# A change to a kernel

A Trainium2 kernel in raw Bass. Each change is traced through the code before it is run; then its result is given, and at the end why.

## The inputs

The reference program's inputs, by name, type and shape:

~~~text
L0_attn_a_x: float32 [4, 256, 256]
L0_attn_a_Wq: float32 [256, 256]
L0_attn_a_bq: float32 [256]
L0_attn_a_Wl: float32 [256, 128]
L0_attn_a_bl: float32 [128]
L0_attn_a_Wk: float32 [128, 256]
L0_attn_a_bk: float32 [256]
L0_attn_a_Wv: float32 [128, 256]
L0_attn_a_bv: float32 [256]
L0_attn_a_Wq2kv: float32 [16, 64]
L0_attn_a_Wkv2h: float32 [64, 16]
L0_attn_a_bkv2h: float32 [16]
L0_attn_a_Wo: float32 [256, 256]
L0_attn_a_bo: float32 [256]
L0_attn_b_wq: float32 [256, 256]
L0_attn_b_wk: float32 [256, 256]
L0_attn_b_wv: float32 [256, 256]
L0_attn_b_wo: float32 [256, 256]
L0_attn_b_inv_freq: float32 [8]
L0_ffn_Wg: float32 [8, 256]
L0_ffn_W1: float32 [896, 256]
L0_ffn_W2: float32 [256, 896]
L0_ffn_W3: float32 [896, 256]
L0_ffn_A1: float32 [8, 32, 256]
L0_ffn_B1: float32 [8, 896, 32]
L0_ffn_A2: float32 [8, 32, 896]
L0_ffn_B2: float32 [8, 256, 32]
L0_ffn_A3: float32 [8, 32, 256]
L0_ffn_B3: float32 [8, 896, 32]
L1_attn_a_Wq: float32 [192, 256]
L1_attn_a_Wk: float32 [192, 256]
L1_attn_a_Wv: float32 [384, 256]
L1_attn_a_Wb: float32 [6, 256]
L1_attn_a_Wa: float32 [6, 256]
L1_attn_a_A_log: float32 [6]
L1_attn_a_dt_bias: float32 [6]
L1_attn_a_conv_wq: float32 [192, 4]
L1_attn_a_conv_wk: float32 [192, 4]
L1_attn_a_conv_wv: float32 [384, 4]
L1_attn_a_Wg: float32 [384, 256]
L1_attn_a_norm_w: float32 [64]
L1_attn_a_Wo: float32 [256, 384]
L1_attn_b_Wqkv_w: float32 [288, 256]
L1_attn_b_Wqkv_b: float32 [288]
L1_attn_b_out_w: float32 [256, 256]
L1_attn_b_out_b: float32 [256]
L1_ffn_proj1: float32 [1024, 256]
L1_ffn_proj1_bias: float32 [1024]
L1_ffn_proj2: float32 [256, 1024]
L1_ffn_proj2_bias: float32 [256]
L1_ffn_gate_w: float32 [256, 8]
~~~

## The kernel

This version passes the check below. Parts that the changes do not touch are left out, as marked.

~~~python
from contextlib import ExitStack
import concourse.bass as bass
from concourse import mybir
F32 = mybir.dt.float32
BF16 = mybir.dt.bfloat16
U32 = mybir.dt.uint32
ALU = mybir.AluOpType
ACT = mybir.ActivationFunctionType
AX = mybir.AxisListType
P = 128
B, T, D = 4, 256, 256
S = 2
NT = T // P
KD = D // P
BANKS, BANK = 8, 512
NEG = -1.0e30
NH, HD = 16, 16
HP = 4
NB = 4
NU = NH // NB
QG = P // HD
QTL = NH // QG
SCB = 3
PW = 32
HW = 3 * P
F, E, R, TOPK = 896, 8, 32, 2
# ... lines 27 to 36 left out
BASE = 16
# ... lines 38 to 48 left out
        self.last = [b - BANKS for b in range(BANKS)]
# ... lines 50 to 58 left out
    def claim(self, key, fills=1):
        b = self.run.pop(0) if self.run else min(self.lane, key=lambda b: self.last[b])
        self.last[b] = self.n
        self.n += 1
        before = self.uses[b]
        self.uses[b] += 1
        self.at[key] = (b, self.fills[b], before + 1)
        self.fills[b] += fills
        return b, before
    def bank(self, key):
        return self.at[key][0]
    def filled(self, key, fill=1):
# ... lines 71 to 73 left out
def hybrid_kernel(nc, x_in, masks, packs, where, out):
    with ExitStack() as ctx:
# ... lines 76 to 89 left out
        identb = sb("identb", [P, P], BF16)
        negb = sb("negb", [P, P], BF16)
# ... lines 92 to 99 left out
        X = [sb(f"X{s}", [P, NT, D]) for s in range(B)]
# ... lines 101 to 106 left out
        PR = 2
        mats = sb("mats", [P, 4, NB * HW])
        negmax = alternate(lambda s: sb(f"negmax{s}", [P, PR, NT, NB]))
# ... lines 110 to 125 left out
        kT, vT, QT, KpT, latT, pvs, prob, probT, ctxn, ctxT = ([] for _ in range(10))
# ... lines 127 to 156 left out
        rot, rtmp, bV, prod, sc, pw = [], [], [], [], [], []
# ... lines 158 to 191 left out
        NM = GH * NT
# ... lines 193 to 220 left out
        banks = ctx.enter_context(nc.psum_tensor("bank", [P, BANKS * BANK], F32))
        bank = [banks[:, b * BANK:(b + 1) * BANK] for b in range(BANKS)]
# ... lines 223 to 230 left out
        def nth(s, per, n):
            return s // S * per + n
        full = [sem(f"full{b}") for b in range(BANKS)]
# ... lines 234 to 241 left out
        max_ready = each("max_ready")
        pvs_ready = each("pvs_ready")
# ... lines 244 to 274 left out
        ring = Ring()
        def psum(key, *shape):
            v = bank[ring.bank(key)]
            n = 1
            for d in shape:
                n *= d
            v = v[:, 0:n]
            if len(shape) > 1:
                names = "abcd"[:len(shape)]
                v = v.rearrange("p (" + " ".join(names) + ") -> p " + " ".join(names),
                                **{names[i]: shape[i] for i in range(len(shape))})
            return v
        def wait_full(eng, key, fill=1):
            eng.wait_ge(full[ring.bank(key)], ring.filled(key, fill))
        def wait_drained(eng, key):
            eng.wait_ge(drained[ring.bank(key)], ring.drained(key))
        def claim(pe, key, fills=1):
            b, before = ring.claim(key, fills)
            if before:
                pe.wait_ge(drained[b], before)
            return bank[b]
        def drain_of(key):
            return drained[ring.bank(key)]
        def weights_out(eng, k, s, u, b):
            key = ("pT", k, s, u, b)
            wait_full(eng, key)
            if u:
                wait_full(eng, ("pv", k, s, u - 1))
            dst = probT[s][:, b * BANK:(b + 1) * BANK]
            if eng is nc.scalar:
                ins = eng.activation(dst, psum(key, BANK), ACT.Copy)
            else:
                ins = eng.tensor_copy(dst, psum(key, BANK))
            ins.then_inc(drain_of(key), 1)
        SILUS = [im for m in range(FT + 2) for im in ((0, m), (1, m - 2)) if 0 <= im[1] < FT]
        def silu_at(i, m):
            return SILUS.index((i, m))
        def bcast(ap, n):
            return ap.unsqueeze(ap.ndim if hasattr(ap, "ndim") else len(ap.shape)).broadcast_to(list(ap.shape) + [n])
        def half_blocks(v, l, odd):
            return v.rearrange("p m (n two w) -> p m n two w", two=2, w=1 << l)[:, :, :, odd, :]
        def qk_pairs(s, a, hh):
            n = hh.stop - hh.start
            return (rot[s][:, a, hh, :].unsqueeze(2).broadcast_to([P, n, NH, HD]),
                    rot[s][:, a, NH:2 * NH, :].unsqueeze(1).broadcast_to([P, n, NH, HD]))
        def pv_pairs(s, a, hh):
# ... lines 321 to 327 stand in the diff
                return dict(x_first=range(0, 4), down=range(0, 4), down_sum=range(4, 6)).get(name, late)
            if not halves[0]:
                return range(BANKS)
            if s % 2 == 0:
                return range(0, 3)
            return dict(values=range(3, 4), scores=range(4, 8), weights=range(4, 8)).get(name, range(3, 8))
        def program(stage):
            def ffn_in(k, s, *pieces):
                return [("ffn_in", k, (s, i)) for i in pieces]
            def half_(k, s, a):
                return [("ffn_half", k, (s, a))] + [("ffn_out", k, s)] * a
            halves[0] = False
# ... lines 340 to 348 left out
            stream(stage, units(0, 0) + units(0, 1),
                   {5: [("out_in", 0, 0)], 6: [("out_proj", 0, 0), ("norm_x", 1, 0)], 7: [("norm_t", 1, 0)]})
            for other in (("router", 0, 0), ("out_in", 0, 1), ("spread_t", 0, 0), ("top_exp", 0, 0),
                          ("out_proj", 0, 1), ("spread", 0, 0), ("gates", 0, 0), ("norm_x", 1, 1)):
                stage(*other)
            experts(stage, 0, 0, {1: [("norm_t", 1, 1)], 2: [("angles", 0, 0)], 3: [("router", 0, 1), ("top_exp", 0, 1), ("gates", 0, 1)],
                                  5: [("spread_t", 0, 1)], 6: [("spread", 0, 1)]})
# ... lines 356 to 363 left out
            for other in (("out_in", 1, b), ("kv_fold", 0, c), ("out_proj", 1, b), ("norm_x", 7, b)):
# ... lines 365 to 367 left out
            for other in (("out_in", 0, c), ("norm_t", 0, d), ("out_proj", 0, c), ("latent", 0, d),
                          ("norm_x", 1, c), ("kv", 0, d), ("norm_t", 1, c), ("kv_fold", 0, d), ("router", 0, c)):
                stage(*other)
            halves[0] = True
            for other in (("scores", 0, (d, 0)), ("weights", 0, (d, 0)), ("spread_t", 0, c), ("top_exp", 0, c),
                          ("values", 0, (d, 0)), ("scores", 0, (d, 1)), ("spread", 0, c), ("values_t", 0, (d, 0)),
                          ("gates", 0, c)):
                stage(*other)
            experts(stage, 0, c, {"f1": [("weights", 0, (d, 1))],
                                  "f2": [("values", 0, (d, 1)), ("scores", 0, (d, 2))],
                                  2: [("values_t", 0, (d, 1))], "f3": [("weights", 0, (d, 2))],
                                  3: [("values", 0, (d, 2)), ("scores", 0, (d, 3))],
                                  "f4": [("values_t", 0, (d, 2))], 4: [("weights", 0, (d, 3))],
                                  "f5": [("values", 0, (d, 3))], 5: [("values_t", 0, (d, 3))],
                                  6: [("out_in", 0, d)], 7: [("out_proj", 0, d), ("norm_x", 1, d)],
                                  "down00": [("norm_t", 1, d), ("router", 0, d), ("top_exp", 0, d), ("gates", 0, d)],
                                  "down01": [("spread_t", 0, d)], "down10": [("spread", 0, d)]})
            halves[0] = False
# ... lines 386 to 390 left out
            for other in [("out_in", 1, d)] + half_(1, c, 0) + [("out_proj", 1, d), ("norm_x", 7, d)] + \
                    half_(1, c, 1) + [("norm_t", 7, d)] + ffn_in(1, d, 0, 1, 2, 3) + half_(1, d, 0) + half_(1, d, 1):
                stage(*other)
        def border(stage, a, b):
# ... lines 395 to 400 left out
            for other in [("out_in", 1, a), ("ffn_in", 0, (b, 3)), ("out_proj", 1, a), ("norm_x", 7, a),
# ... lines 402 to 405 left out
        def middle(stage, a, b):
            weave[0] = True
            stage("x_first", 0, (b, 0))
# ... lines 409 to 411 left out
            stage("router", 1, a)
            stage("lora", 0, b)
            stage("spread_t", 1, a)
            stage("top_exp", 1, a)
            stage("spread", 1, a)
            stage("x_first", 1, (a, 0))
# ... lines 418 to 420 left out
            stage("router", 1, b)
            stage("lora", 1, a)
            stage("spread_t", 1, b)
            stage("top_exp", 1, b)
            stage("spread", 1, b)
            weave[0] = False
            stage("x_first", 1, (b, 0))
# ... lines 428 to 457 left out
        def chain(stage, s, beside):
            for l in range(FIRST, LEVELS):
# ... lines 460 to 462 left out
                for b in beside.get(l, ()):
                    stage(*b)
        def token_heads(s):
            pieces = [("head_scores", 0, (s, a, h)) for a in range(NT) for h in range(HP)] \
                + [("head_mix", 0, (s, a, h)) for a in range(NT) for h in range(HP)]
            beside = {"f1": [("norm_t", 2, s)], 1: [("heads_in", 0, s)]}
            slots = [1, "f2", 2, 2, "f3", 3, "f4", 4, 4, "f5", 5, 5, "f6", 6, 6, 7]
            for slot, piece in zip(slots, pieces):
                beside.setdefault(slot, []).append(piece)
            beside["down10"] = [("head_out_t", 0, s), ("head_out", 0, s), ("norm_x", 3, s)]
            beside["down11"] = [("norm_t", 3, s)]
            return beside
        def experts(stage, k, s, beside):
            def others(slot):
                for b in beside.get(slot, ()):
                    stage(*b)
            for m in range(FT + 2):
                if m < FT and (m or (k == 0 and s % 2 == 0)):
                    stage("x_first", k, (s, m))
# ... lines 482 to 484 left out
                if weave[0] and m >= 4:
                    summing[0] = True
# ... lines 487 to 493 left out
            summing[0] = False
            stage("lora_t", k, s)
        def units(k, s):
            return [(k, s, u) for u in range(NU)]
        def stream(stage, todo, beside):
            def others(i):
                for b in beside.get(i, ()):
                    stage(*b)
            def unit(name, i):
                k, s, u = todo[i]
                stage(name, k, (s, u))
# ... lines 505 to 520 stand in the diff
        block = ctx.enter_context(nc.Block())
        @block.sync
        def _(sp):
            for s in range(B):
                if s == S:
                    sp.wait_ge(loaded[1], 16)
                    for g in range(2, len(packs)):
                        sp.dma_start(pk[g][:, :], packs[g]).then_inc(loaded[g], 16)
                sp.dma_start(X[s][:, :, :], x_in[s].rearrange("(a p) d -> p a d", p=P)).then_inc(x_loaded[s], 16)
            for s in range(B):
# ... lines 531 to 534 left out
        def _(pe):
            def mm(o, l, r, start, stop=True):
                return pe.matmul(o, l, r, start=start, stop=stop, skip_group_check=True)
            ones4 = identb[:, :].unsqueeze(1).broadcast_to([P, BANK // P, P])
            def warm(o, n):
                for _ in range(n):
                    mm(o.rearrange("p (c t) -> p c t", c=BANK // P), identb[:, :], ones4, True)
            def transposes(key, src, n, idle=0, ready=None):
                o = claim(pe, key)
                warm(o, idle)
# ... lines 545 to 550 left out
            def group(o, pairs, start=True):
                for i, (l, r) in enumerate(pairs):
                    last = mm(o, l, r, start and i == 0, i == len(pairs) - 1)
# ... lines 554 to 558 left out
            def proj(key, s, weights, tiles, per, k=KD):
                for i in range(0, tiles, per):
                    o = claim(pe, key + (i // per,))
                    for j in range(i, min(i + per, tiles)):
                        last = group(o[:, (j - i) * T:(j - i + 1) * T],
                                     [(weights(c, j), XnT[s][:, c, :]) for c in range(k)])
# ... lines 565 to 606 left out
                last.then_inc(full[ring.bank(("vp", 1, s))], 1)
            def scores(k, su):
                s, u = su
                if (k, s, u) == (0, 0, 0):
                    pe.wait_ge(const_ready, 6)
                if u == 0:
                    wait_drained(pe, ("q", k, s, 0))
                    wait_drained(pe, ("kp", k, s))
                    wait_drained(pe, ("vp", k, s))
# ... lines 616 to 632 stand in the diff
                    o = claim(pe, ("pT", k, s, u, b))
                    for c in range(4 * b, 4 * b + 4):
                        if c % 3 == 0:
                            wait_drained(pe, ("sc", k, s, u, c // 3))
                        last = pe.transpose(o[:, (c - 4 * b) * P:(c - 4 * b + 1) * P],
                                            prob[s][:, u % PR, c * P:(c + 1) * P], ident)
                    last.then_inc(full[ring.bank(("pT", k, s, u, b))], 1)
# ... lines 640 to 646 stand in the diff
                for j in range(NB):
                    mm(o[32 * j:32 * j + 32, 0:T], Vp[s][:, 0, j, :], pt[:, j * HW:j * HW + T], True, False)
                for j in range(NB):
                    last = mm(o[32 * j:32 * j + 32, P:T], Vp[s][:, 1, j, :], pt[:, j * HW + T:(j + 1) * HW], False)
                last.then_inc(full[ring.bank(("pv", k, s, u))], 1)
            def values_t(k, su):
                s, u = su
                o = bank[ring.bank(("pv", k, s, u))]
                pe.wait_ge(pvs_ready[s], nth(s, 2 * NU, k * NU + u + 1))
                for a in range(NT):
                    last = pe.transpose(o[:, T + a * P:T + (a + 1) * P], pvs[s][:, u % PR, a * P:(a + 1) * P], ident)
                last.then_inc(full[ring.bank(("pv", k, s, u))], 1)
            def out_in(k, s):
                pe.wait_ge(ctx_ready[s], nth(s, 2, k + 1))
                transposes(("ctxT", k, s), lambda t, a: ctxn[s][:, a, t * P:(t + 1) * P], KD)
            def out_proj(k, s):
# ... lines 663 to 672 left out
            def router(k, s):
# ... lines 674 to 685 left out
            def spread_t(k, s):
# ... lines 687 to 693 left out
            def spread(k, s):
# ... lines 695 to 697 left out
                for i in range(2):
                    o = claim(pe, ("ex", r, i))
                    for t in range(KER):
                        last = mm(o[:, t * T:(t + 1) * T], ex[:, i, t * P:(t + 1) * P], onehotT[s][:, :], True)
                    last.then_inc(full[ring.bank(("ex", r, i))], 1)
            def x_first(k, sm):
# ... lines 704 to 708 left out
                for n, (wt, bt) in enumerate(((w1, b1), (w3_, b3))):
                    group_ = [(wt[:, c, c0], XnT[s][:, c, :]) for c in range(KD)]
                    for c, (l, q) in enumerate(group_):
                        mm(o[:, n * T:(n + 1) * T], l, q, n + c == 0, False)
# ... lines 713 to 727 left out
            def down(k, sia):
# ... lines 729 to 734 left out
                for m in range(FT):
                    if i == 1 and a == 0:
                        wait_drained(pe, ("x", r, m))
                    last = mm(o[:, :], x2T[s][:, i, m, a * P:(a + 1) * P], wd[:, m, :], m == 0, m == FT - 1)
# ... lines 739 to 818 left out
            def delta_decay(_, s):
# ... lines 820 to 823 left out
                mm(o[:, GH:2 * GH], w("low_strict"), gl[:, 0, :], True).then_inc(full[ring.bank(("gd", s))], 1)
# ... lines 825 to 844 left out
            def delta_mats(_, s):
                for name, right in (("A", KbT), ("PT", QTt)):
# ... lines 847 to 853 left out
                    for b in range(4):
                        o = bank[ring.bank((name, s, b))]
                        r0 = slice(32 * b, 32 * b + 32)
# ... lines 857 to 908 left out
            def delta_u(_, s):
# ... lines 910 to 919 left out
                for h in range(GH):
                    r0 = 32 * (h % 4)
# ... lines 922 to 924 left out
            def delta_s(_, s):
# ... lines 926 to 928 left out
                for h in range(GH):
                    r0 = 32 * (h % 4)
# ... lines 931 to 934 left out
            def delta_v(_, sb_):
                s, lo, hi = sb_
                wait_drained(pe, ("S1", s))
                wait_drained(pe, ("Uk", s))
                for b in range(lo, hi):
                    o = claim(pe, ("U1", s, b))
                    warm(o, 2)
                    r0 = slice(32 * b, 32 * b + 32)
                    for t in range(2 if b < 2 else 1):
                        h = b + 4 * t
                        last = group(o[:, t * DV:(t + 1) * DV],
                                     [(Wms[:, h, 1, :], bv[s][:, 1, h * DV:(h + 1) * DV]),
                                      (Ukns[s][r0, t, :], S1s[s][r0, t, :])])
                    last.then_inc(full[ring.bank(("U1", s, b))], 1)
            def delta_o(_, s):
# ... lines 950 to 952 left out
                warm(o, 2)
                for h in range(GH):
                    last = mm(o[:, h * DV:(h + 1) * DV], PT[s][:, h, 0, :], U0s[s][:, h * DV:(h + 1) * DV], True)
                last.then_inc(full[ring.bank(("O", s, 0))], 1)
                wait_drained(pe, ("Qg", s))
                for b in range(4):
                    o = claim(pe, ("O1", s, b))
                    warm(o, 2)
                    wait_drained(pe, ("U1", s, b))
                    r0 = slice(32 * b, 32 * b + 32)
                    for t in range(2 if b < 2 else 1):
                        h = b + 4 * t
                        last = group(o[:, t * DV:(t + 1) * DV],
                                     [(PT[s][:, h, 1, :], U1s[s][:, h * DV:(h + 1) * DV]),
                                      (QgT[s][r0, t, :], S1s[s][r0, t, :])])
                    last.then_inc(full[ring.bank(("O1", s, b))], 1)
            def delta_out_t(_, s):
                for i, (lo, hi) in enumerate(((0, 2), (2, VT))):
                    transposes(("onT", s, i), lambda t, a: on[s][:, a, (lo + t) * P:(lo + t + 1) * P], hi - lo,
# ... lines 972 to 1006 left out
            table = dict(delta_sq=nothing, consts=nothing, top_exp=nothing, ffn_half=ffn_half, delta_expand=nothing, delta_diag=nothing, conv_tap=nothing, gates=nothing, down_sum=down_sum, angles=nothing, norm_x=nothing, norm_t=norm_t, latent=latent, kv=kv, kv_fold=kv_fold,
                         scores=scores, weights=weights, values=values, values_t=values_t, out_in=out_in, out_proj=out_proj, router=router, spread_t=spread_t, spread=spread, x_first=x_first,
                         x_second=x_second, down=down, lora_t=lora_t, lora=lora,
                         heads_in=heads_in, head_scores=nothing, head_mix=nothing, head_out_t=head_out_t,
                         head_out=head_out, delta_gate=delta_gate, delta_conv=delta_conv, delta_log=nothing, delta_g1=nothing, conv_silu=nothing,
                         delta_qk=nothing, delta_on=nothing,
                         delta_tok=delta_tok, delta_decay=delta_decay, delta_rows=delta_rows, delta_mats=delta_mats,
                         delta_base=delta_base, delta_solve=nothing, delta_start=delta_start, delta_turn=delta_turn, delta_level=delta_level, delta_u=delta_u, delta_s=delta_s,
                         delta_v=delta_v, delta_o=delta_o, delta_out_t=delta_out_t, delta_out=delta_out, ffn_in=ffn_in, ffn_out=nothing, qkv_b=qkv_b)
# ... lines 1016 to 1022 left out
        def _(act):
# ... lines 1024 to 1027 left out
                return count[0]
            def move(key, dst, src, func=ACT.Copy, **kw):
                act.activation(dst, src, func, **kw).then_inc(drain_of(key), 1)
            def norm_t(k, s):
                key = ("xnT", k, s)
                wait_full(act, key)
                move(key, XnT[s][:, :, :], psum(key, KD, T))
            def latent(_, s):
                key = ("lat", s, 0)
                wait_full(act, key)
# ... lines 1038 to 1056 stand in the diff
            def weights(k, su):
                weights_out(act, k, *su, SCB - 1)
            def out_in(k, s):
                key = ("ctxT", k, s)
                wait_full(act, key)
                if k == 0:
                    move(key, ctxT[s][:, :, :], psum(key, KD, T), ACT.Identity, bias=w("a_b2"))
                else:
                    move(key, ctxT[s][:, :, :], psum(key, KD, T))
            def router(k, s):
# ... lines 1067 to 1071 left out
            def top_exp_(k, s):
                act.wait_ge(top_diff[s], nth(s, 2, k + 1))
                act.activation(rw[s][:, 2, :], rw[s][:, 3, :], ACT.Exp).then_inc(top_exp[s], 1)
            def spread_t(k, s):
# ... lines 1076 to 1090 left out
            def x_first(k, sm):
# ... lines 1092 to 1102 left out
            def head_scores(_, sah):
                s, a, h = sah
                if h == HP - 1:
                    act.wait_ge(b_in[s], nth(s, NT, a + 1))
                    act.activation(pw[s][:, a], sc[s][:, a], ACT.Exp, scale=HD ** -0.5).then_inc(b_exp[s], 1)
# ... lines 1108 to 1111 left out
            def delta_gate(_, s):
                act.wait_ge(gate_in[s], nth(s, 1, 1))
                act.activation(expo[s][:, :, :], expin[s][:, :, :], ACT.Exp).then_inc(gate_exp[s], 1)
# ... lines 1115 to 1133 left out
            def delta_tok(_, s):
                for a in range(NT):
                    for i, (lo, hi) in enumerate(((0, 4), (4, GT))):
                        key = ("tm", s, a, i)
                        wait_full(act, key)
                        move(key, tokm[s][:, a, lo * P:hi * P], psum(key, (hi - lo) * P))
            def delta_decay(_, s):
                key = ("gd", s)
                wait_full(act, key)
                move(key, gdec[s][:, :, :], psum(key, 2, GH), ACT.Exp)
                for q in range(GH // 2):
                    key = ("L", s, q)
                    wait_full(act, key)
                    move(key, GEs[:, 2 * q:2 * q + 2].rearrange("p h a i -> p (h a i)"), psum(key, BANK), ACT.Exp)
# ... lines 1148 to 1192 left out
            def delta_v(_, sb_):
                s, lo, hi = sb_
# ... lines 1195 to 1223 left out
            def angles(_, s):
# ... lines 1225 to 1229 left out
                act.activation(expA[:, :], w("c_alog"), ACT.Exp).then_inc(trig_out, 1)
            table = dict(delta_sq=nothing, consts=nothing, top_exp=top_exp_, ffn_half=nothing, delta_expand=nothing, delta_diag=nothing, conv_tap=conv_tap, gates=nothing, down_sum=nothing, angles=angles, norm_x=nothing, norm_t=norm_t, latent=latent, kv=nothing, kv_fold=nothing,
                         scores=scores, weights=weights, values=values, values_t=nothing, out_in=out_in, out_proj=nothing, router=router, spread_t=spread_t, spread=nothing, x_first=x_first,
# ... lines 1233 to 1244 left out
        def _(dve):
# ... lines 1246 to 1257 left out
            def residual(key, s, n=NT * D):
# ... lines 1259 to 1261 left out
                dve.tensor_tensor(xf, psum(key, n), xf, ALU.add).then_inc(drain_of(key), 1)
# ... lines 1263 to 1285 left out
            def queries(k, s, name, scale):
# ... lines 1287 to 1290 left out
                for t in range(QTL):
                    ins = dve.tensor_scalar(QT[s][:, t, :], o[:, t, :], bq[:, t:t + 1], scale, ALU.add, ALU.mult)
                    if t == 0:
                        link(ins)
                ins.then_inc(drain_of(key), 1)
            def latent(_, s):
                queries(0, s, "a_bq", 64 ** -0.5)
            def kv(_, s):
                for name, dst, bias in (("kT", kT, w("a_bk")), ("vT", vT, w("a_bv"))):
# ... lines 1300 to 1302 left out
                    for c in range(KD):
                        ins = dve.tensor_scalar(dst[s][:, c, :], o[:, c, :], bias[:, c:c + 1], None, ALU.add)
                        if c == 0:
                            link(ins)
                    ins.then_inc(drain_of(key), 1)
            def kv_fold(_, s):
# ... lines 1309 to 1311 left out
                for i in range(2):
                    ins = dve.tensor_scalar(KpT[s][:, i, :], psum(key, T), own[:, i:i + 1], None, ALU.mult)
                    if i == 0:
                        step(ins)
                ins.then_inc(drain_of(key), 1)
                key = ("vp", 0, s)
                wait_full(dve, key)
                dve.tensor_copy(Vp[s][:, :, :, 0:HD], psum(key, NT, NB, HD)).then_inc(drain_of(key), 1)
                bias_in("a_bo", s)
            def qkv_b(_, s):
# ... lines 1322 to 1325 left out
                for i in range(2):
                    ins = dve.tensor_scalar(KpT[s][:, i, :], psum(key, T), w("d_bk"), own[:, i:i + 1],
# ... lines 1328 to 1330 left out
                ins.then_inc(drain_of(key), 1)
# ... lines 1332 to 1334 left out
                for j in range(NB):
                    ins = dve.tensor_tensor(Vp[s][:, :, j, 0:HD], o,
                                            w("d_bv").unsqueeze(1).broadcast_to([P, NT, HD]), ALU.add)
                    if j < NB - 1:
                        link(ins)
                ins.then_inc(drain_of(key), 1)
            def scores(k, su):
                s, u = su
                b0 = ring.bank(("sc", k, s, u, 0))
                for h in range(2):
                    for j in (2 * h, 2 * h + 1):
                        wait_full(dve, ("sc", k, s, u, j))
                        if u >= PR:
                            wait_drained(dve, ("sc", k, s, u - PR, j))
                    o = banks[:, (b0 + 2 * h) * BANK:(b0 + 2 * h + 2) * BANK].rearrange("p (j n) -> p j n", j=2)
                    dve.tensor_reduce(negmax[s][:, u % PR, 1, 2 * h:2 * h + 2], o[:, :, P:HW], AX.X, ALU.max,
# ... lines 1351 to 1356 stand in the diff
            def values_t(k, su):
                s, u = su
                key = ("pv", k, s, u)
                wait_full(dve, key, 2)
                o = psum(key, 2, NT, NB, PW)[:, 1]
                link(dve.reciprocal(rsum[s][:, u % PR], o[:, :, :, HD]))
                c = ctxn[s][:, :, :].rearrange("p a (j u d) -> p a j u d", j=NB, u=NU)
                dve.tensor_tensor(c[:, :, :, u, :], o[:, :, :, 0:HD], bcast(rsum[s][:, u % PR], HD), ALU.mult)\
                   .then_inc(drain_of(key), 1)
                if u == NU - 1:
                    for v in range(NU):
                        wait_drained(dve, ("pv", k, s, v))
                    dve.sem_inc(ctx_ready[s], 1)
            def out_proj(k, s):
                residual(("y", k, s), s)
            def router(k, s):
# ... lines 1373 to 1375 left out
                dve.tensor_copy(lg[s][:, :, :], psum(key, NT, E)).then_inc(drain_of(key), 1)
# ... lines 1377 to 1405 left out
            def spread(k, s):
# ... lines 1407 to 1409 left out
                for i in range(2):
# ... lines 1411 to 1416 left out
                    dve.sem_inc(drain_of(key), 1)
            def product(k, s, i, m):
# ... lines 1419 to 1422 left out
                dve.tensor_tensor(x2T[s][:, i, m, :], psum(key, 2, T)[:, 1, :], silu_x[s][:, n % SX, :], ALU.mult)\
                   .then_inc(x2_first[s] if i == 0 else drain_of(key), 1)
            def x_first(k, sm):
# ... lines 1426 to 1428 left out
            def down(k, sia):
# ... lines 1430 to 1438 left out
                dve.tensor_tensor(dst[s][:, a].rearrange("p (e r) -> p e r", e=E),
                                  o[:, 1, :].rearrange("p (e r) -> p e r", e=E),
                                  bcast(onehotw[s][:, a, i, :], R), ALU.mult).then_inc(drain_of(key), 1)
# ... lines 1442 to 1448 left out
            def heads_in(_, s):
                dve.wait_ge(trig_out, 3)
                for a in range(NT):
# ... lines 1452 to 1461 left out
                    ins.then_inc(drain_of(key), 1)
# ... lines 1463 to 1497 left out
            def delta_gate(_, s):
# ... lines 1499 to 1503 left out
                dve.tensor_tensor(sm[:, 0], o[:, :, 1, :], w("c_dt").unsqueeze(1).broadcast_to([P, NT, GH]),
                                  ALU.add).then_inc(drain_of(key), 1)
# ... lines 1506 to 1508 left out
            def conv_tap(_, si):
# ... lines 1510 to 1530 left out
                dve.sem_inc(drain_of(key), 1)
# ... lines 1532 to 1587 left out
            def delta_mats(_, s):
# ... lines 1589 to 1592 left out
                def under_decays(name, dst):
                    for b in range(4):
# ... lines 1595 to 1599 left out
                        dve.tensor_tensor(dst[:, sl].rearrange("p h a i -> p h (a i)"), o,
                                          GEs[:, sl].rearrange("p h a i -> p h (a i)"), ALU.mult)\
                           .then_inc(drain_of(key), 1)
                under_decays("A", ATs[s])
                under_decays("PT", PT[s])
            def delta_diag(_, s):
# ... lines 1606 to 1612 left out
                unit = own16[:, 2 * BASE:3 * BASE].unsqueeze(1).broadcast_to([P, NM, BASE])
# ... lines 1614 to 1617 left out
                dve.tensor_tensor(v, v, unit, ALU.add).then_inc(diag_ready[s], 1)
            def delta_solve(_, sr):
                s, lo, hi = sr
# ... lines 1621 to 1635 left out
            def delta_level(_, sl):
                s, l = sl
                for q in range(GH // 2):
# ... lines 1639 to 1642 left out
                    dve.tensor_tensor(Yms[:, 2 * q:2 * q + 2].rearrange("p h a i -> p (h a) i"),
                                      psum(key, 2 * NT, P),
                                      levb[:, l - FIRST, :].unsqueeze(1).broadcast_to([P, 2 * NT, P]), ALU.mult)\
                       .then_inc(drain_of(key), 1)
                for q in range(GH // 2):
# ... lines 1648 to 1654 left out
                    dve.tensor_tensor(v, v, half_blocks(psum(key, 2 * NT, P), l, 1), ALU.subtract)\
                       .then_inc(drain_of(key), 1)
            def delta_o(_, s):
# ... lines 1658 to 1665 left out
                dve.tensor_tensor(on[s][:, 0, :], psum(key, GV), gate[s][:, 0, :], ALU.mult)\
                   .then_inc(drain_of(key), 1)
                for b in range(4):
# ... lines 1669 to 1671 left out
                    dve.tensor_tensor(on[s][:, 1, :].rearrange(hd, d=DV)[:, h, :], psum(key, n, DV),
                                      gate[s][:, 1, :].rearrange(hd, d=DV)[:, h, :], ALU.mult)\
                       .then_inc(drain_of(key), 1)
# ... lines 1675 to 1688 left out
            def consts(_, s):
                dve.wait_ge(loaded[0], 16)
                dve.wait_ge(masks_loaded, 16)
                dve.tensor_copy(identb[:, :], ident).then_inc(const_ready, 1)
                dve.tensor_copy(negb[:, :], raw[:, 0:P]).then_inc(const_ready, 1)
# ... lines 1694 to 1701 left out
            def angles(_, s):
# ... lines 1703 to 1715 left out
                for i, (quarter, shift) in enumerate(((0.0, 0.0), (0.25, PI2 / 4))):
# ... lines 1717 to 1719 left out
                    plink(dve.scalar_tensor_tensor(out=trig[:, i, :], in0=trig[:, 3, :], scalar=-C1, in1=trig[:, 2, :],
                                                   op0=ALU.mult, op1=ALU.add))
                    plink(dve.scalar_tensor_tensor(out=trig[:, i, :], in0=trig[:, 3, :], scalar=-C2, in1=trig[:, i, :],
                                                   op0=ALU.mult, op1=ALU.add))
                    plink(dve.scalar_tensor_tensor(out=trig[:, i, :], in0=trig[:, 3, :], scalar=-C3, in1=trig[:, i, :],
                                                   op0=ALU.mult, op1=ALU.add))
                    plink(dve.tensor_scalar(trig[:, i, :], trig[:, i, :], shift, 3.1415925, ALU.add, ALU.min))
                    ins = dve.tensor_scalar(trig[:, i, :], trig[:, i, :], -3.1415925, None, ALU.max)
                    if i == 0:
# ... lines 1729 to 1735 stand in the diff
                         delta_qk=delta_qk, delta_on=delta_on,
                         delta_tok=nothing, delta_decay=nothing, delta_rows=nothing, delta_mats=delta_mats,
                         delta_base=nothing, delta_solve=delta_solve, delta_start=nothing, delta_turn=nothing, delta_level=delta_level, delta_u=nothing, delta_s=nothing,
                         delta_v=nothing, delta_o=delta_o, delta_out_t=nothing, delta_out=delta_out, ffn_in=nothing, ffn_out=ffn_out, qkv_b=qkv_b)
            for s in range(S):
                dve.memset(Vp[s][:, :, :, HD:HD + 1], 1.0).then_inc(prep, 1)
                dve.memset(Vp[s][:, :, :, HD + 1:PW], 0.0).then_inc(prep, 1)
            program(lambda name, k, s: table[name](k, s))
        @block.gpsimd
        def _(pool):
            def step(ins):
                ins.then_inc(pool_step, 1)
            def power(dst, src, shape):
                return pool.tensor_tensor(dst, src, half[:, 0:1].broadcast_to(shape) if len(shape) == 2 else
                                          half[:, 0:1].unsqueeze(1).broadcast_to(shape), ALU.pow)
# ... lines 1751 to 1753 left out
            def delta_gate(_, s):
                for a in range(NT):
                    wait_drained(pool, ("gt", s, a))
                pool.tensor_tensor(gate[s][:, :, :].rearrange("p a (h d) -> p (a h) d", d=DV),
                                   gate[s][:, :, :].rearrange("p a (h d) -> p (a h) d", d=DV),
                                   w("c_norm").unsqueeze(1).broadcast_to([P, NT * GH, DV]), ALU.mult)\
                    .then_inc(gn_ready[s], 1)
            def delta_g1(_, s):
# ... lines 1762 to 1766 left out
                for a in range(NT):
                    ins = pool.tensor_tensor(GEs[:, :, a, :], w("low_strict").unsqueeze(1).broadcast_to([P, GH, P]),
# ... lines 1769 to 1775 left out
                pool.tensor_copy(picks.rearrange("p j (b c) -> p j b c", c=BASE),
                                 ident.rearrange("p (b j) -> p j b", j=BASE).unsqueeze(3)
                                 .broadcast_to([P, BASE, NBASE, BASE])).then_inc(picks_ready[s], 1)
# ... lines 1779 to 1795 left out
            table = dict(delta_sq=delta_sq, consts=nothing, top_exp=nothing, ffn_half=nothing, delta_expand=nothing, delta_diag=nothing, conv_tap=nothing, gates=nothing, down_sum=nothing, angles=nothing, norm_x=norm_x, norm_t=nothing, latent=nothing, kv=nothing, kv_fold=nothing,
                         scores=nothing, weights=nothing, values=nothing, values_t=nothing, out_in=nothing, out_proj=nothing, router=nothing, spread_t=nothing, spread=nothing, x_first=nothing,
                         x_second=nothing, down=nothing, lora_t=nothing, lora=nothing,
                         heads_in=nothing, head_scores=nothing, head_mix=nothing, head_out_t=nothing,
                         head_out=nothing, delta_gate=delta_gate, delta_conv=nothing, delta_log=nothing, delta_g1=delta_g1, conv_silu=nothing,
                         delta_qk=nothing, delta_on=nothing,
                         delta_tok=nothing, delta_decay=nothing, delta_rows=nothing, delta_mats=nothing,
                         delta_base=nothing, delta_solve=nothing, delta_start=nothing, delta_turn=nothing, delta_level=nothing, delta_u=nothing, delta_s=nothing,
                         delta_v=nothing, delta_o=delta_o, delta_out_t=nothing, delta_out=nothing, ffn_in=nothing, ffn_out=nothing, qkv_b=nothing)
# ... lines 1805 to 1807 left out
def lay_out(inp):
# ... lines 1809 to 1816 left out
    def rows(v):
        return np.broadcast_to(np.asarray(v).reshape(1, -1), (P, np.asarray(v).size))
    def units(m):
        return m.reshape(m.shape[0], NB, NU // 2, 2, HD).transpose(0, 2, 1, 3, 4).reshape(m.shape[0], NH * HD)
    i, j = np.arange(P)[:, None], np.arange(P)[None, :]
    kfold = np.zeros((NB, 64, NB, 2, HD), f)
    vfold = np.zeros((NB, 64, NB, HD), f)
    for g in range(NB):
        kfold[g, :, g, :, :] = a["L0_attn_a_Wq2kv"].T[:, None, :]
        vfold[g, :, g, :] = a["L0_attn_a_Wkv2h"]
    spread = np.zeros((2 * E, 2, E, R), f)
    for e in range(E):
        spread[e, 0, e] = 1.0
        spread[E + e, 1, e] = 1.0
        spread[e, 1, e] = -1.0
# ... lines 1832 to 1903 left out
~~~

## The check

Each version is built for the chip and then run in the instruction-level simulator with its race detector on. The run must end, and the outputs must be finite and agree with the reference within bounds. A version can fail by a data race, a semaphore race, a deadlock, NaN or inf, wrong values, a read of memory that it has not written, or a refusal by the build. The simulator fills memory that was never written with NaN and refuses most reads of bytes that still belong to an earlier tile.

## Change 1, to the kernel above

~~~diff
--- before.py
+++ after.py
@@ -321,7 +321,7 @@
             n = hh.stop - hh.start
             return (pw[s][:, a, hh].unsqueeze(2).broadcast_to([P, n, HD, NH]),
                     bV[s][:, a].unsqueeze(1).broadcast_to([P, n, HD, NH]))
-        halves, weave, summing, alone = [False], [False], [False], [False]
+        halves, weave, summing = [False], [False], [False]
         def lanes(name, k, s):
             if weave[0]:
                 late = range(6, 8) if summing[0] else range(4, 8)
@@ -505,16 +505,14 @@
             unit("scores", 0)
             others(-1)
             for i in range(len(todo) + 1):
-                if i:
-                    alone[0] = not beside.get(i - 1)
-                    unit("values", i - 1)
-                    alone[0] = False
                 if i + 1 < len(todo):
                     unit("scores", i + 1)
                 if i:
-                    unit("values_t", i - 1)
+                    unit("values", i - 1)
                 if i < len(todo):
                     unit("weights", i)
+                if i:
+                    unit("values_t", i - 1)
                 others(i)
         def nothing(k, s):
             pass
@@ -616,17 +614,16 @@
                 t, v = divmod(u, 2)
                 ring.run_of(NB)
                 for j in range(NB):
-                    claim(pe, ("sc", k, s, u, j))
+                    o = claim(pe, ("sc", k, s, u, j))[:, 0:HW].rearrange("p (c t) -> p c t", c=3)
+                    mm(o[:, 0::2, :], identb[:, :], negb[:, :].unsqueeze(1).broadcast_to([P, 2, P]), True, False)
                 for tile in (1, 0):
                     for j in range(NB):
                         o = bank[ring.bank(("sc", k, s, u, j))]
                         r0 = slice(32 * j, 32 * j + 32)
-                        mm(o[:, P:HW] if tile else o[:, 0:P], QT[s][r0, t, tile * P:(tile + 1) * P],
-                           KpT[s][r0, v, 0:(tile + 1) * P], tile == 1)
-                for j in range(NB):
-                    o = bank[ring.bank(("sc", k, s, u, j))][:, 0:HW].rearrange("p (c t) -> p c t", c=3)
-                    mm(o[:, 0::2, :], identb[:, :], negb[:, :].unsqueeze(1).broadcast_to([P, 2, P]), False)\
-                        .then_inc(full[ring.bank(("sc", k, s, u, j))], 1)
+                        last = mm(o[:, P:HW] if tile else o[:, 0:P], QT[s][r0, t, tile * P:(tile + 1) * P],
+                                  KpT[s][r0, v, 0:(tile + 1) * P], False)
+                        if tile == 0:
+                            last.then_inc(full[ring.bank(("sc", k, s, u, j))], 1)
             def weights(k, su):
                 s, u = su
                 for b in range(SCB):
@@ -640,7 +637,6 @@
             def values(k, su):
                 s, u = su
                 o = claim(pe, ("pv", k, s, u), fills=2)
-                warm(o, 7 if alone[0] else 0)
                 for b in range(SCB):
                     wait_drained(pe, ("pT", k, s, u, b))
                 pt = probT[s]
@@ -1038,19 +1034,22 @@
                 move(key, latT[s][:, :], psum(key, T), ACT.Silu, bias=w("a_bl"))
             def scores(k, su):
                 s, u = su
-                for j in range(NB):
-                    key = ("sc", k, s, u, j)
-                    if j % 2 == 0:
-                        act.wait_ge(max_ready[s], nth(s, 8 * NU, 4 * (k * NU + u) + 2 * (j // 2) + 2))
-                    if u >= PR and j == 0:
-                        for b in range(SCB):
-                            wait_full(act, ("pT", k, s, u - PR, b))
-                    for tile, (lo, hi) in ((1, (P, HW)), (0, (0, P))):
-                        ins = act.activation(prob[s][:, u % PR, j * HW + lo:j * HW + hi], psum(key, BANK)[:, lo:hi],
-                                             ACT.Exp, bias=negmax[s][:, u % PR, tile, j:j + 1])
-                    ins.then_inc(drain_of(key), 1)
+                if u >= PR:
+                    for b in range(SCB):
+                        wait_full(act, ("pT", k, s, u - PR, b))
+                for h in range(2):
+                    for n, (tile, lo, hi) in enumerate(((1, P, HW), (0, 0, P))):
+                        act.wait_ge(max_ready[s], nth(s, 8 * NU, 4 * (k * NU + u) + 2 * h + n + 1))
+                        for j in (2 * h, 2 * h + 1):
+                            key = ("sc", k, s, u, j)
+                            ins = act.activation(prob[s][:, u % PR, j * HW + lo:j * HW + hi], psum(key, BANK)[:, lo:hi],
+                                                 ACT.Exp, bias=negmax[s][:, u % PR, tile, j:j + 1])
+                            if tile == 0:
+                                ins.then_inc(drain_of(key), 1)
             def values(k, su):
                 s, u = su
+                if not halves[0]:
+                    return
                 key = ("pv", k, s, u)
                 wait_full(act, key)
                 act.activation(pvs[s][:, u % PR, :], psum(key, T), ACT.Copy).then_inc(pvs_ready[s], 1)
@@ -1351,6 +1350,13 @@
                                       negate=True).then_inc(max_ready[s], 1)
                     dve.tensor_reduce(negmax[s][:, u % PR, 0, 2 * h:2 * h + 2], o[:, :, 0:P], AX.X, ALU.max,
                                       negate=True).then_inc(max_ready[s], 1)
+            def values(k, su):
+                s, u = su
+                if halves[0]:
+                    return
+                key = ("pv", k, s, u)
+                wait_full(dve, key)
+                dve.tensor_copy(pvs[s][:, u % PR, :], psum(key, T)).then_inc(pvs_ready[s], 1)
             def weights(k, su):
                 for b in range(SCB - 1):
                     weights_out(dve, k, *su, b)
@@ -1729,7 +1735,7 @@
                         plink(ins)
                 ins.then_inc(trig_in, 1)
             table = dict(delta_sq=delta_sq, consts=consts, top_exp=nothing, ffn_half=nothing, delta_expand=delta_expand, delta_diag=delta_diag, conv_tap=conv_tap, gates=gates, down_sum=nothing, angles=angles, norm_x=norm_x, norm_t=nothing, latent=latent, kv=kv, kv_fold=kv_fold,
-                         scores=scores, weights=weights, values=nothing, values_t=values_t, out_in=nothing, out_proj=out_proj, router=router, spread_t=nothing, spread=spread, x_first=x_first,
+                         scores=scores, weights=weights, values=values, values_t=values_t, out_in=nothing, out_proj=out_proj, router=router, spread_t=nothing, spread=spread, x_first=x_first,
                          x_second=x_second, down=down, lora_t=lora_t, lora=lora,
                          heads_in=heads_in, head_scores=head_scores, head_mix=head_mix, head_out_t=nothing,
                          head_out=head_out, delta_gate=delta_gate, delta_conv=nothing, delta_log=delta_log, delta_g1=nothing, conv_silu=nothing,
~~~

### Trace

1. The hunks in diff order.
 - `halves, weave, summing`: the `alone` list goes.
 - `stream`: the order becomes scores(i+1), values(i-1), weights(i), values_t(i-1).
 - PE `scores`: the mask matmul moves to the front with start=True; both score matmuls use start=False; `full` is incremented by the tile 0 matmul. It touches the four `sc` banks.
 - PE `values`: the `warm` call goes.
 - ACT `scores`: finer `max_ready` waits, loop over h, then tile, then j; reads `sc` banks, writes `prob`. ACT `values` returns unless `halves[0]`.
 - DVE `values`: new, copies the `pv` bank into `pvs` and increments `pvs_ready[s]`.
 - DVE table: `values=values`.

2. `alone`. Its printed uses were the list, the two settings in `stream`, and `warm(o, 7 if alone[0] else 0)`. All three go together. The warm matmuls wrote `o` before the real start=True matmul, so no result depended on them.

3. Mask first: do the written bits still give the sum? Per bank, `mm(o[:, 0::2, :], ..., True, False)` writes columns 0..127 and 256..383 on 128 partitions. The Trainium skill's page "PSUM — Partial Sum Buffer" states that a first matmul clears the bits of the whole bank on the quadrants written, and that a later one adds where a bit is set and overwrites where it is clear.
 Tile 1 then writes columns 128..383 with start=False: 128..255 are clear and overwritten, 256..383 are added to the mask. Tile 0 adds on 0..127. Columns 384..511 are not read, since the readers stop at `HW` = 384. Sums match the old ones: 0 + s or -1e30 + s.
 `identb` and `negb` come after `pe.wait_ge(const_ready, 6)`, which stays at unit (0,0,0). Row tiles j = 0..3 go to four different banks. Values close.

4. `full` count: tile 0 is the second trip of `for tile in (1, 0)`, so each bank gets one increment, after its last matmul. `claim(...)` has fills=1. Matmuls complete in program order, so the increment covers the mask and tile 1 as well. Closed.

5. Slots in the new `stream`. For todo of 8 units, i=0: scores(1), weights(0). i=1: scores(2), values(0), weights(1), values_t(0). i=4: scores(5), values(3), weights(4), values_t(3). i=8: values(7), values_t(7).
 Can a claim wait on a drain that needs later PE work? At scores(i+1) the older holders are sc(i), pT(i-1) and pv(i-2); PE has issued everything their drains need, values_t(i-2) included. Between values(i-1) and values_t(i-1) only three pT claims occur. `lanes` gives all 8 banks here, and pv(i-1) is the newest claim, so `min(... self.last[b])` takes three other banks. No cycle. The body of `run_of` is left out, but any bank it can pick at scores(i+1) has its drain's PE work already issued.

6. `probT` reuse: `weights_out` waits `("pv", k, s, u - 1)` when u > 0. PE issues values(i-1) before weights(i), and so does every consumer. For `prob`, ACT scores(u) waits for pT(u-2) `full` on all three banks, now before the first exp; those transposes were issued one iteration earlier. Closed by `wait_full(act, ("pT", k, s, u - PR, b))`.

7. New DVE `values`. Operands: PSUM fp32 columns 0..255 into SBUF `pvs`, legal for DVE. It waits `full` for pv, then increments. PE `values_t` waits `nth(s, 2 * NU, k * NU + u + 1)` and transposes into columns 256..511 of the same bank only after the copy.
 Can `pvs[u%2]` be overwritten early? PE issues the transposes of u-2 before the matmuls of u, and the copy waits for the latter. Closed.
 Can ACT and DVE both or neither increment? Both test the same `halves[0]`, which each engine's walk of `program` sets at the same stages. For d, ACT gives the k=0 increments and DVE the k=1 ones; PE awaits each before it issues the next use, so no wait can be met by the wrong increment. The table entry is switched, so DVE does run it.

8. ACT `scores` counts. Each unit gets four DVE increments: h0 tile 1, h0 tile 0, h1 tile 1, h1 tile 0. For k=0, u=0 ACT waits 1, 2, 3, 4; for u=2, 9, 10, 11, 12; for k=1, u=3, 29..32, and 8*NU = 32. So each `negmax` slice is written before its exp. The drain increments on tile 0, after tile 1 of the same bank on the in-order ACT queue, and PE transposes wait on it. Data values close.

9. Who else reads the bank when ACT starts? DVE, for h=0, issues
 `dve.tensor_reduce(negmax[s][:, u % PR, 1, ...], o[:, :, P:HW], ...)` (increment to 1), then
 `dve.tensor_reduce(negmax[s][:, u % PR, 0, ...], o[:, :, 0:P], ...)` (increment to 2),
 both over banks b0 and b0+1 on all partitions.
 Old ACT waited `2 * (j // 2) + 2`, that is 2, so both reductions had ended before its first read. New ACT waits `2 * h + n + 1` = 1 and then reads `psum(key, BANK)[:, 128:384]` of b0 and b0+1. From 1 to 2 DVE is still reading columns 0..127 of the same two banks. Nothing orders ACT's tile 1 exps against DVE's tile 0 reduction; the wait for 2 comes only after those exps are issued. The same happens at h=1 with 3 against 4, and in every unit.

10. Does a read against a read on disjoint columns matter? The same PSUM page says that two engines on one bank and quadrant collide, ScalarE read with VectorE read included, same bytes or disjoint columns, with an error and wrong data. All four quadrants are shared here. The next DVE instruction follows at once and covers 2 x 128 elements, and ACT is released at the same moment, so overlap is the normal schedule wherever ACT is idle and waiting. The remaining doubt is whether the detector counts two reads as a conflict; the byte ranges alone hold no write.

11. Weighing. Written bits, counts, slots, buffer reuse and the moved `pvs` copy all close, and no deadlock or wrong value follows from the arithmetic. The one uncovered access is ACT's tile 1 exp beside DVE's tile 0 reduction in the same score bank, where the old wait for two increments kept the engines apart. The forecast is a PSUM bank conflict at the first score unit. If two reads are not counted, the change should pass.

Verdict before the run: it fails with a data race (chance of passing: 48 in 100).

### Result

The version failed with a data race.

~~~text
PsumBankConflict: PSUM bank conflict (core 0): Activation READ(bank) and the earlier DVE READ(bank) both use PSUM bank 0, partitions 0-31, and nothing orders them: the earlier instruction is DVE instruction #46 and engine Activation is only synchronized with DVE instructions through #45.
Prior Instruction I-7605 : DVE TensorReduce out=[dt.float32@negmax0_set:[[16, 128], [1, 2]]] in=[dt.float32@bank_set:[[4096, 128], [512, 2], [1, 128]]] op=AluOpType.max axis=AxisListType.X negate=True  update:S[max_ready0]++1
Current Instruction I-5881 : ACT Activation wait:S[max_ready0]>=1 out=[dt.float32@scr0_set+2176:[[7360, 128], [1, 256]]] in=[dt.float32@bank_set+128:[[4096, 128], [1, 256]], dt.float32@negmax0_set+4:[[16, 128], [1, 1]], 1, 0] func=ActivationFunctionType.Exp 
~~~

## Trying a fix

Steps 9 and 10 found it: `wait:S[max_ready0]>=1` lets ACT I-5881 read bank 0 while DVE #46, I-7605, may still read it; ACT is synchronized only through #45. The repair waits for both reductions, count `2 * h + 2`, before each half's exps.

~~~diff
--- before.py
+++ after.py
@@ -1039,6 +1039,6 @@
                         wait_full(act, ("pT", k, s, u - PR, b))
                 for h in range(2):
-                    for n, (tile, lo, hi) in enumerate(((1, P, HW), (0, 0, P))):
-                        act.wait_ge(max_ready[s], nth(s, 8 * NU, 4 * (k * NU + u) + 2 * h + n + 1))
+                    act.wait_ge(max_ready[s], nth(s, 8 * NU, 4 * (k * NU + u) + 2 * h + 2))
+                    for tile, lo, hi in ((1, P, HW), (0, 0, P)):
                         for j in (2 * h, 2 * h + 1):
                             key = ("sc", k, s, u, j)
~~~

Counts 2 and 4 within each unit follow both reductions of the half, so ACT meets no DVE read in its two banks; the reductions of h=1 use the other two. DVE never waits for the exps of the same unit, so no cycle appears. The remaining risk is a second fault hidden behind the first, in the new slot order or the moved `pvs` copy. Their waits close in the printed lines, which weighs toward a pass. Chance of passing: 87 in 100.

The patched version passed the check.

The run confirms that the conflict is gone and that no fault hid behind it in the simulator; the patched version was not run on a chip. The patch cures the fault and gives up only the start of the tile 1 exps beside the tile 0 reduction. The forecast's "DVE never waits for the exps of the same unit" is true of DVE `scores` alone: DVE `weights` waits for transposes that need those exps. That wait comes later, so no cycle follows.

## Why change 1 failed

The rule that decides the case goes by bank and 32-partition quadrant, so disjoint columns and read against read do not excuse an overlap. It comes from the Trainium skill's PSUM page, and the message applies it. Before the change, the wait `2 * (j // 2) + 2` kept ACT off a pair of banks until both reductions had ended.

A chip would be harmed where the two overlap: the page measures ScalarE-read against VectorE-read as `PSUM_COLLISION`, with mostly wrong data for colliding readers.

The trace in hindsight. The forecast was right. Step 9 decided it. Step 10's doubt, "whether the detector counts two reads as a conflict", is settled: the message names a read on both sides. Step 5 rested partly on the left-out body of `run_of`. Step 8's "29..32" for k=1, u=3 is right: 4*(4+3)+1 to +4. The patched version keeps the mask-first matmuls, the new stage order, the DVE `values` copy and ACT's loop over h, tile and j, so its pass agrees with steps 3 to 7 as far as the simulator reaches; no run tested one of these hunks alone.

To carry over. When a wait on a semaphore raised by several instructions of one engine is split into finer counts, check whether a later one of them still reads or writes a PSUM bank and 32-partition quadrant that the released instruction on another engine reads or writes. Disjoint columns and read against read do not excuse the overlap.
